# A change to a kernel

A Trainium2 kernel in Tile. Each change is traced through the code before it is run; then its result is given, and at the end why.

## The reference

~~~python
import numpy as np
import jax
import jax.numpy as jnp
def _softmax(x, axis=-1):
    return jax.nn.softmax(x, axis=axis)
def _gelu(x):
    return jax.nn.gelu(x, approximate=True)
def _silu(x):
    return jax.nn.silu(x)
def _sigmoid(x):
    return jax.nn.sigmoid(x)
def _layernorm(x, axis=-1, eps=1e-05):
    m = jnp.mean(x, axis=axis, keepdims=True)
    v = jnp.var(x, axis=axis, keepdims=True)
    return (x - m) / jnp.sqrt(v + eps)
def _scatter_add(tgt, idx, src, axis=0):
    return tgt.at[idx].add(src)
def _segment_sum(src, seg, n):
    return jax.ops.segment_sum(src, seg, n)
kernel_name = 'mk_seq_postln_d1_jaxref_r4_1a40e1'
def setup_inputs(seed: int=0):
    np.random.seed(seed)
    _w = jnp.asarray
    def _L0_attn_setup():
        import jax, jax.numpy as jnp
        import numpy as np
        import math
        B, N, E, D = (4, 2048, 256, 64)
        key = jax.random.key(seed)
        kx, kq, kk, kv, ko = jax.random.split(key, 5)
        x = jax.random.normal(kx, (B, N, E), dtype=jnp.float32)
        wq = jnp.sign(jax.random.normal(kq, (D, E), dtype=jnp.float32)) / math.sqrt(E)
        wk = jnp.sign(jax.random.normal(kk, (D, E), dtype=jnp.float32)) / math.sqrt(E)
        wv = jnp.sign(jax.random.normal(kv, (D, E), dtype=jnp.float32)) / math.sqrt(E)
        wo = jnp.sign(jax.random.normal(ko, (E, D), dtype=jnp.float32)) / math.sqrt(D)
        return {'x': x, 'wq': wq, 'wk': wk, 'wv': wv, 'wo': wo}
    _L0_attn_in = _L0_attn_setup()
    def _L0_ffn_setup():
        import jax, jax.numpy as jnp
        import numpy as np
        D_IN, D_HID = (256, 1024)
        def _ternary(key, shape):
            return jax.random.randint(key, shape, -1, 2).astype(jnp.float32)
        def _tlin(x, w, s):
            return jnp.einsum('bsi,oi->bso', x, w) * s
        key = jax.random.key(seed)
        ks = jax.random.split(key, 12)
        inv = lambda fan: 1.0 / np.sqrt(fan).astype(np.float32)
        return {'x': jax.random.normal(ks[0], (4, 512, D_IN), dtype=jnp.float32), 'w1_w': _ternary(ks[1], (D_HID, D_IN)), 'w1_s': jax.random.uniform(ks[2], (D_HID,), dtype=jnp.float32) * inv(D_IN), 'w2_w': _ternary(ks[3], (D_HID, D_IN)), 'w2_s': jax.random.uniform(ks[4], (D_HID,), dtype=jnp.float32) * inv(D_IN), 'h1_w': _ternary(ks[5], (D_HID, D_HID)), 'h1_s': jax.random.uniform(ks[6], (D_HID,), dtype=jnp.float32) * inv(D_HID), 'h2_w': _ternary(ks[7], (D_HID, D_HID)), 'h2_s': jax.random.uniform(ks[8], (D_HID,), dtype=jnp.float32) * inv(D_HID), 'w3_w': _ternary(ks[9], (D_IN, D_HID)), 'w3_s': jax.random.uniform(ks[10], (D_IN,), dtype=jnp.float32) * inv(D_HID)}
    _L0_ffn_in = _L0_ffn_setup()
    _d = {'L0_attn_x': _L0_attn_in['x'], 'L0_attn_wq': _L0_attn_in['wq'], 'L0_attn_wk': _L0_attn_in['wk'], 'L0_attn_wv': _L0_attn_in['wv'], 'L0_attn_wo': _L0_attn_in['wo'], 'L0_ffn_w1_w': _L0_ffn_in['w1_w'], 'L0_ffn_w1_s': _L0_ffn_in['w1_s'], 'L0_ffn_w2_w': _L0_ffn_in['w2_w'], 'L0_ffn_w2_s': _L0_ffn_in['w2_s'], 'L0_ffn_h1_w': _L0_ffn_in['h1_w'], 'L0_ffn_h1_s': _L0_ffn_in['h1_s'], 'L0_ffn_h2_w': _L0_ffn_in['h2_w'], 'L0_ffn_h2_s': _L0_ffn_in['h2_s'], 'L0_ffn_w3_w': _L0_ffn_in['w3_w'], 'L0_ffn_w3_s': _L0_ffn_in['w3_s']}
    _x0 = _d['L0_attn_x']
    _d['L0_attn_x'] = jax.random.normal(jax.random.fold_in(jax.random.key(seed), 1), (1, 4096, 256), dtype=_x0.dtype)
    del _x0
    return _d
def reference(L0_attn_x, L0_attn_wq, L0_attn_wk, L0_attn_wv, L0_attn_wo, L0_ffn_w1_w, L0_ffn_w1_s, L0_ffn_w2_w, L0_ffn_w2_s, L0_ffn_h1_w, L0_ffn_h1_s, L0_ffn_h2_w, L0_ffn_h2_s, L0_ffn_w3_w, L0_ffn_w3_s):
    def _L0_attn_ref(x, wq, wk, wv, wo):
        import jax, jax.numpy as jnp
        import numpy as np
        import math
        B, N, E, D = (4, 2048, 256, 64)
        Q = jnp.einsum('bne,de->bnd', x, wq)
        K = jnp.einsum('bne,de->bnd', x, wk)
        V = jnp.einsum('bne,de->bnd', x, wv)
        energy = jnp.einsum('bnd,bne->bde', K, V)
        context = jnp.einsum('bnd,bde->bne', Q, energy)
        context = context * jnp.asarray(math.sqrt(3.0 / D), dtype=context.dtype)
        out = jnp.einsum('bnd,ed->bne', context, wo)
        return out
    def _L0_ffn_ref(x, w1_w, w1_s, w2_w, w2_s, h1_w, h1_s, h2_w, h2_s, w3_w, w3_s):
        import jax, jax.numpy as jnp
        import numpy as np
        D_IN, D_HID = (256, 1024)
        def _ternary(key, shape):
            return jax.random.randint(key, shape, -1, 2).astype(jnp.float32)
        def _tlin(x, w, s):
            return jnp.einsum('bsi,oi->bso', x, w) * s
        h = jax.nn.silu(_tlin(x, w1_w, w1_s)) * _tlin(x, w2_w, w2_s)
        h = jax.nn.gelu(_tlin(h, h1_w, h1_s), approximate=False)
        h = jax.nn.gelu(_tlin(h, h2_w, h2_s), approximate=False)
        return _tlin(h, w3_w, w3_s)
    x = L0_attn_x
    x = _layernorm(x + _L0_attn_ref(x, L0_attn_wq, L0_attn_wk, L0_attn_wv, L0_attn_wo), axis=-1)
    x = _layernorm(x + _L0_ffn_ref(x, L0_ffn_w1_w, L0_ffn_w1_s, L0_ffn_w2_w, L0_ffn_w2_s, L0_ffn_h1_w, L0_ffn_h1_s, L0_ffn_h2_w, L0_ffn_h2_s, L0_ffn_w3_w, L0_ffn_w3_s), axis=-1)
    return x
_drawn_inputs = setup_inputs
def setup_inputs(seed=0):
    import zlib
    import numpy as np
    out = dict(_drawn_inputs(seed))
    spreads = {}
    factors = {'L0_ffn_w1_w': 8.0,
     'L0_ffn_w1_s': 8.0,
     'L0_ffn_w2_w': 8.0,
     'L0_ffn_w2_s': 8.0,
     'L0_ffn_h1_w': 8.0,
     'L0_ffn_h1_s': 8.0,
     'L0_ffn_h2_w': 8.0,
     'L0_ffn_h2_s': 8.0,
     'L0_ffn_w3_w': 8.0,
     'L0_ffn_w3_s': 8.0}
    for name, (base, spread) in spreads.items():
        noise = np.random.default_rng([zlib.crc32(name.encode()), seed]).standard_normal(out[name].shape)
        drawn = base * np.exp(spread * noise) if base else spread * noise
        out[name] = jnp.asarray(drawn.astype(out[name].dtype))
    for name, factor in factors.items():
        out[name] = (out[name] * factor).astype(out[name].dtype)
    return out
~~~

## The kernel

This version passes the check below. Parts that the changes do not touch are left out, as marked.

~~~python
import functools
import math
from collections import deque
from contextlib import ExitStack
import concourse.bass as bass
import concourse.tile as tile
from concourse import mybir
from concourse.masks import make_identity
from concourse._compat import with_exitstack
F32 = mybir.dt.float32
FR = mybir.dt.float32r
BF = mybir.dt.bfloat16
I32 = mybir.dt.int32
AF = mybir.ActivationFunctionType
ALU = mybir.AluOpType
AX = mybir.AxisListType
PSUM = bass.MemoryType.PSUM
DRAM = bass.MemoryType.DRAM
P = 128
B = 32
NTOK = 4096
E = 256
D = 64
H = 1024
T = 512
NT = NTOK // T
NP = NT // 2
NS = T // P
KE = E // P
KH = H // P
HK = KH // 2
EPS = 1e-5
WARM = 6
CSCALE = math.sqrt(3.0 / D)
SPREAD = 2.0**5
S1, S2, S3, S4, A11, A12, A22 = range(7)
AGAIN = [getattr(mybir.EngineType, e) for e in ("Activation", "PE", "DVE", "SP")]
@with_exitstack
def block_kernel(ctx: ExitStack, tc: tile.TileContext, a: dict, out: bass.AP):
    nc = tc.nc
    cp = ctx.enter_context(tc.tile_pool(name="const", bufs=1))
    def const(name, shape, dt=F32):
        return cp.tile(shape, dt, tag=name, name=name)
# ... lines 44 to 53 left out
    eps = const("eps", [P, 1])
    m2hi = const("m2hi", [P, E], FR)
    m2lo = const("m2lo", [P, E], FR)
    flag = const("flag", [1, 1], I32)
    def rstd_of(pool, mv, tag, n=NS):
        r = pool.tile([P, NS], F32, tag=f"r{tag}", name=f"r{tag}")
        nc.vector.tensor_scalar(r[:, :n], mv[:, :n, 1], EPS, None, ALU.add)
        nc.gpsimd.tensor_tensor(r[:, :n], r[:, :n], mhalf[:, :n], ALU.pow)
        return r
    fast = ExitStack()
    fast.enter_context(tc.manual_schedule())
    dp = fast.enter_context(tc.tile_pool(name="dram", bufs=1, space=DRAM))
    bp = fast.enter_context(tc.tile_pool(name="banks", bufs=1, space=PSUM))
    wp = fast.enter_context(tc.tile_pool(name="weights", bufs=1))
    p1 = fast.enter_context(tc.tile_pool(name="one", bufs=1))
    p2 = fast.enter_context(tc.tile_pool(name="two", bufs=2))
    p3 = fast.enter_context(tc.tile_pool(name="three", bufs=3))
    bank = [bp.tile([P, T], F32, tag=f"bank{i}", name=f"bank{i}") for i in range(8)]
# ... lines 72 to 75 left out
    def weight(name, shape):
        return wp.tile(shape, FR, tag=name, name=name)
    w1 = weight("w1", [P, KE, H])
    w2 = weight("w2", [P, KE, H])
    w3 = weight("w3", [P, KH, E])
    wq = weight("wq", [P, KE, P])
    stacks = weight("stk", [P, NT, T])
    stk = [stacks[:, t, :] for t in range(NT)]
    fb = [wp.tile([P, HK, T], F32, tag=f"f{i}", name=f"f{i}") for i in range(6)]
    ops = [(weight(f"hi{i}", [P, HK, T]), weight(f"lo{i}", [P, HK, T])) for i in range(3)]
    xT = wp.tile([P, 2, KE, T], F32, tag="xT", name="xT")
    sw = [
        dp.tile([7, 2, P, HK, T // 2], F32, tag=f"sw{i}", name=f"sw{i}") for i in range(2)
    ]
    x2 = {}
    def load_x(t):
        x = p2.tile([P, NS, E], F32, tag="x", name=f"x{t}")
        for g in range(NS // 2):
            c = slice(2 * g, 2 * g + 2)
            nc.sync.dma_start(out=x[:, c, :], in_=a["x"][t][:, c, :])
        return x
    def attention_out(t):
        ps = []
        for g in range(NS // 2):
            po = aux[g].rearrange("p (j e) -> p j e", j=2)
            for j in range(2):
                q = stk[t][:, (2 * g + j) * P : (2 * g + j + 1) * P]
                nc.tensor.matmul(po[:, j, :], q, m2hi, start=True, stop=False)
                nc.tensor.matmul(po[:, j, :], q, m2lo, start=False, stop=True)
            ps.append(po)
        return ps
    def norm_stats(us, mv, s0):
        st = p2.tile([P, 2, 6], F32, tag="bn", name="bn")
        for j, u in enumerate(us):
            nc.vector.bn_stats(st[:, j, :], u)
        for j in range(len(us)):
            nc.vector.bn_aggr(mv[:, s0 + j, :], st[:, j, :])
    def attend_norm(t, x, ps, pool):
        mv = p2.tile([P, NS, 2], F32, tag="mv1", name=f"mv1_{t}")
        y = pool.tile([P, NS, E], F32, tag=f"x2_{t // 2 % 2}", name=f"x2_{t}", bufs=2)
        r = {}
        x2[t] = y
        def add(g, j=slice(0, 2)):
            u = x[:, 2 * g : 2 * g + 2, :][:, j, :]
            nc.vector.tensor_tensor(u, u, ps[g][:, j, :], ALU.add)
        def stats(g):
            norm_stats([x[:, 2 * g + j, :] for j in range(2)], mv, 2 * g)
        def root(g):
            r[g] = rstd_of(p2, mv[:, 2 * g : 2 * g + 2, :], "a", 2)
        def norm(s, engine=nc.vector):
            engine.tensor_scalar(
                y[:, s, :], x[:, s, :], mv[:, s, 0:1],
                r[s // 2][:, s % 2 : s % 2 + 1], ALU.subtract, ALU.mult,
            )
        def norm_on_act(minus):
            for s in range(NS):
                nc.scalar.activation(
                    y[:, s, :], x[:, s, :], AF.Identity, bias=minus[:, s : s + 1], scale=1.0
                )
                nc.scalar.activation(
                    y[:, s, :], y[:, s, :], AF.Identity, scale=r[s // 2][:, s % 2 : s % 2 + 1]
                )
        def minus_mean():
            m = p2.tile([P, NS], F32, tag="mm", name=f"mm{t}")
            nc.vector.tensor_scalar(m, mv[:, :, 0], -1.0, None, ALU.mult)
            return m
        norm.on_act = norm_on_act, minus_mean
        return add, stats, root, norm
    def turn_on_pe(t, slot):
        hi, lo = slot
        j = t % 2
        def turn(s0, s1):
            for k in range(KE):
                for s in range(s0, s1):
                    nc.tensor.transpose(
                        aux[k][:, s * P : (s + 1) * P], x2[t][:, s, k * P : (k + 1) * P], ident
                    )
        def split(s0, s1):
            c = slice(s0 * P, s1 * P)
            for k in range(KE):
                h = hi[:, 2 * j + k, c]
                nc.scalar.copy(h, aux[k][:, c])
                nc.vector.tensor_tensor(
                    lo[:, 2 * j + k, c], aux[k][:, c], h.bitcast(F32), ALU.subtract
                )
        return turn, split
    moves = deque()
    def move_blocks(t, x):
        n = P // B
        for k in range(KE):
            c = xT[:, t % 2, k, :].rearrange("p (s t) -> p s t", s=NS)
            for i in range(n):
                for q in range(n):
                    moves.append(
                        functools.partial(
                            (nc.sync, nc.gpsimd)[len(moves) % 2].dma_start,
                            out=c[i * B : (i + 1) * B, :, q * B : (q + 1) * B],
                            in_=x[q * B : (q + 1) * B, :, k * P + i * B : k * P + (i + 1) * B],
                        )
                    )
    def move(n):
        for _ in range(min(n, len(moves))):
            moves.popleft()()
    taken = [1]
    def next_slot():
        s = ops[taken[0] % 3]
        taken[0] += 1
        return s
    def convert(src):
        hi, lo = next_slot()
        for h in range(2):
            c = slice(2 * h, 2 * h + 2)
            nc.scalar.copy(hi[:, c, :], src[:, c, :])
            nc.vector.tensor_tensor(
                lo[:, c, :], src[:, c, :], hi[:, c, :].bitcast(F32), ALU.subtract
            )
        return hi, lo
    MOVES = 14
    FILL = {2: 2.0, 3: 4.0, 4: 1.5, 5: 3.5}
    PLACE = {A11: (0, 0), A12: (HK, 0), A22: (HK, T)}
    ORDER = [A11, A12, S2, S1, S3, A22, S4]
    wanted = deque((p, layer, m, h) for p in range(NP) for layer in range(2) for m in ORDER for h in range(2))
    held = deque()
    HELD = 5
    def block(layer, m, h):
        k0, o0 = PLACE[m]
        c = slice(o0 + h * T // 2, o0 + (h + 1) * T // 2)
        return a[f"h{layer + 1}"][:, k0 : k0 + HK, c]
    copies = deque((layer, m, h) for layer in range(2) for m in PLACE for h in range(2))
    products = [0]
    COPY = (1, 2, *range(8, 14), *range(15, 19))
    def copy():
        layer, m, h = copies.popleft()
        nc.sync.dma_start(out=sw[layer][m, h], in_=block(layer, m, h))
    def fetch(most=HELD):
        while wanted and len(held) < most:
            p, layer, m, h = wanted.popleft()
            w = p1.tile([P, HK, T // 2], FR, tag="ws", name=f"ws{m}", bufs=HELD)
            if p == 0 and m in PLACE:
                nc.gpsimd.dma_start(out=w, in_=block(layer, m, h))
            else:
                nc.sync.dma_start(out=w.bitcast(F32), in_=sw[layer][m, h])
            held.append(w)
    def product(ps, part, start):
        for h in range(2):
            w = held.popleft()
            for o in range(2):
                for k in range(HK):
                    for i in range(2):
                        nc.tensor.matmul(
                            ps[2 * h + o], w[:, k, o * P : (o + 1) * P], part[i][:, k, :],
                            start=start and k == 0 and i == 0, stop=k == HK - 1 and i == 1,
                            skip_group_check=True,
                        )
        fetch()
        products[0] += 1
        if products[0] in COPY:
            copy()
        move(MOVES)
    def plus(dst, u, v, op=ALU.add, engine=nc.vector):
        engine.tensor_tensor(dst, u, v, op)
    background = deque()
    owed = [0.0]
    checks_due = [0]
    for_act = deque()
    def fill(us):
        if checks_due[0] > 0:
            checks_due[0] -= 1
            check_job()
            if not isinstance(us, list):
                us -= 1.4
        if isinstance(us, list):
# ... lines 248 to 251 left out
        while background and owed[0] > 0:
            cost, job = background.popleft()
            owed[0] -= cost
            job()
        if not background:
            owed[0] = 0.0
    def square_layer(xb, first, sc, tail, spare, ahead=None):
        ba, bb, bc, bd, b5, b6 = xb
        def gelu(dst, src, o):
            nc.scalar.activation(dst, src, AF.Gelu, scale=sc[:, o : o + 1])
        def both(h):
            c = slice(2 * h, 2 * h + 2)
            plus(ba[:, c], bb[:, c], ba[:, c], ALU.subtract)
            plus(b5[:, c], bd[:, c], ba[:, c], ALU.subtract)
        def c11(o):
            plus(b6[:, o], b6[:, o], be[o])
            gelu(b6[:, o], b6[:, o], o)
        def c22(o):
            plus(bb[:, o], bb[:, o], be[o])
            gelu(bb[:, o], bb[:, o], HK + o)
        def c12(o):
            plus(ba[:, o], ba[:, o], be[o])
            gelu(ba[:, o], ba[:, o], o)
        both(0)
        product(al, first[0], True)
        tail()
        both(1)
        t2 = convert(b5)
        for h in range(2):
            c = slice(2 * h, 2 * h + 2)
            plus(bb[:, c], bd[:, c], bb[:, c], ALU.subtract)
        for o in range(HK):
            nc.scalar.copy(b6[:, o], al[o])
        product(be, first[1], True)
        t1 = convert(ba)
        for h in range(2):
            c = slice(2 * h, 2 * h + 2)
            plus(bc[:, c], bc[:, c], b5[:, c], ALU.subtract)
        for o in range(HK):
            c11(o)
        product(al, t2, False)
        t3 = convert(bb)
        fill(spare[2])
        for o in range(HK):
            nc.scalar.copy(ba[:, o], al[o])
        product(be, t1, True)
        t4 = convert(bc)
        fill(spare[3])
        if for_act:
            for_act.popleft()()
        product(al, t3, False)
        x22 = convert(bd)
        fill(spare[4])
        for o in range(HK):
            nc.scalar.copy(bb[:, o], al[o])
        if for_act:
            for_act.popleft()()
        for o in range(HK):
            c22(o)
        product(al, t4, False)
        n1 = convert(b6)
        fill(spare[5])
        for o in range(HK):
            gelu(b5[:, o], al[o], HK + o)
        product(be, x22, False)
        n2 = convert(b5)
        if ahead:
            ahead(bb)
        for o in range(3):
            c12(o)
        return (b6, ba, b5, bb, bc, bd), (n1, n2), functools.partial(c12, 3)
    att = ExitStack()
    q1 = att.enter_context(tc.tile_pool(name="att1", bufs=1))
    q2 = att.enter_context(tc.tile_pool(name="att2", bufs=2))
    wkv = q1.tile([P, KE, P], F32, tag="wkv", name="wkv")
    wo = q1.tile([D, E], F32, tag="wo", name="wo")
    es = q1.tile([D, 2, D], F32, tag="es", name="es")
    warm = q1.tile([P, T], BF, tag="warm", name="warm")
    nc.vector.memset(warm, 0.0)
    zero = q1.tile([P, P], FR, tag="zero", name="zero")
    nc.vector.tensor_copy(zero, warm[:, :P])
    nc.scalar.dma_start(out=wkv, in_=a["wkv"])
    xt = [fb[t // 2][:, 2 * (t % 2) : 2 * (t % 2) + 2, :] for t in range(NT)]
    last = {}
    for t in range(NT):
        for c in (slice(0, T // 2), slice(T // 2, T)) if t == 0 else (slice(0, T),):
            queue = nc.scalar if t == 1 else nc.sync
            last[t] = queue.dma_start(out=xt[t][:, :, c], in_=a["xt"][t][:, :, c])
    make_identity(nc, ident)
    nc.gpsimd.memset(mhalf, -0.5)
    nc.gpsimd.memset(ones, 1.0)
    nc.gpsimd.memset(row, 1.0)
    nc.gpsimd.memset(eps, EPS)
    nc.scalar.activation(once, mhalf[:, :1], AF.Silu)
    nc.scalar.dma_start(out=wo, in_=a["wo"])
    def raw_blocks(layer, k, raw, queue=nc.sync):
        w = a[f"h{layer + 1}"]
        for j in range(2):
            d = queue.dma_start(
                out=raw[:, 2 * j : 2 * j + 2, :].rearrange("p b o -> p (b o)"),
                in_=w[:, k + j * HK, :],
            )
        return d
    def sums(layer, k, raw):
        a11, a21, a12, a22 = (raw[:, i, :].bitcast(F32) for i in range(4))
        if layer == 0 and k < 2:
            so = [
                p1.tile([P, HK, T // 2], FR, tag="ws", name=f"so{layer}", bufs=HELD)
                .rearrange("p k o -> p (k o)").rearrange("p (m o) -> p m o", m=2)
                for _ in range(2)
            ]
        else:
            so = [
                p1.tile([P, 2, T], FR, tag="so", name=f"so{layer}", bufs=2) for _ in range(2)
            ]
        v = [s[:, i, :] for s in so for i in range(2)]
        def store(i):
            nc.gpsimd.dma_start(
                out=sw[layer][2 * i : 2 * i + 2, :, :, k, :].rearrange("m h p o -> p m h o"),
                in_=so[i].bitcast(F32).rearrange("p m (h o) -> p m h o", h=2),
            )
        def first():
            plus(v[0], a21, a22)
            plus(v[1], v[0].bitcast(F32), a11, ALU.subtract)
            store(0)
        def second():
            plus(v[2], a11, a21, ALU.subtract)
            plus(v[3], a12, v[1].bitcast(F32), ALU.subtract)
            store(1)
        return first, second
    xTr = xT.rearrange("p j k t -> p (j k) t")
    raws = fb[4], fb[5], xTr, fb[3]
    xs = {}
    last["raw0"] = raw_blocks(0, 0, raws[0])
    last["raw1"] = raw_blocks(0, 1, raws[1])
    for name, dst in (("s1", s1), ("s2", s2)):
        nc.sync.dma_start(out=dst, in_=a[name])
    xs[0] = load_x(0)
    def after(name, dst, t):
        tc.add_manual_dep(
            nc.gpsimd.dma_start(out=dst, in_=a[name]).ins, last[t].ins.name,
            mybir.DependencyInfo(mybir.DependencyClass.Sync, mybir.DependencyReason.DATA),
            reason="after what is needed first",
        )
    after("wq", wq, 4)
    after("w1", w1, "raw1")
    nc.gpsimd.dma_start(out=w2, in_=a["w2"])
    xs[1] = load_x(1)
    for name, dst in (("hs1", hs1), ("hs2", hs2)):
        nc.sync.dma_start(out=dst, in_=a[name])
    nc.sync.dma_start(out=s3, in_=a["s3"].partition_broadcast(P))
    last["raw2"] = raw_blocks(0, 2, raws[2])
    turn_of_acc = [5]
    def acc():
        turn_of_acc[0] += 1
        return bank[(turn_of_acc[0] - 1) % 6]
    pw = acc()
    for _ in range(WARM):
        nc.tensor.matmul(pw, warm[:, :P], warm, start=True, stop=True)
    for _ in range(WARM):
        nc.tensor.matmul(pw[:, :P], zero, zero, start=True, stop=True)
    pe = aux[0][:, :D]
    xh, xl, kv, pq = {}, {}, {}, {}
    def keys_values(t):
        x = xt[t]
        hi, lo = ops[t % 6 // 2]
        c = slice(2 * (t % 2), 2 * (t % 2) + 2)
        xh[t], xl[t] = hi[:, c, :], lo[:, c, :]
        pk = acc().rearrange("p (s c) -> p s c", s=NS)
        for s in range(NS):
            for k in range(KE):
                nc.tensor.matmul(
                    pk[:, s, :], x[:, k, s * P : (s + 1) * P], wkv[:, k, :],
                    start=(k == 0), stop=(k == KE - 1),
                )
        kv[t] = q2.tile([P, NS, P], F32, tag="kv", name=f"kv{t}")
        nc.scalar.copy(xh[t], x)
        nc.scalar.copy(kv[t], pk)
        nc.vector.tensor_tensor(xl[t], x, xh[t].bitcast(F32), ALU.subtract)
    def energy(t):
        for s in range(NS):
            nc.tensor.matmul(
                pe[:D], kv[t][:, s, :D], kv[t][:, s, D:P],
                start=(t == 0 and s == 0), stop=(t == NT - 1 and s == NS - 1),
            )
    def queries(t, ks=range(KE)):
        if t not in pq:
            pq[t] = acc()
        for k in ks:
            for i, part in enumerate((xh[t], xl[t])):
                nc.tensor.matmul(
                    pq[t], wq[:, k, :], part[:, k, :],
                    start=(k == 0 and i == 0), stop=(k == KE - 1 and i == 1),
                )
    qf = {}
    def stack(t):
        nc.scalar.copy(stk[t], pq[t])
        if t < DIRECT or t >= LATE:
            nc.vector.tensor_tensor(
                stk[t][D:P], pq[t][D:P], stk[t][D:P].bitcast(F32), ALU.subtract
            )
        else:
            if t % 2 or not qf:
                two = p1.tile([P, 2, T], F32, tag="so", name=f"qf{t}", bufs=2)
                qf.update({t + i: two[:, i, :] for i in range(2)})
            nc.scalar.copy(qf[t][D:P], pq[t][D:P])
    def stack_lo(t):
        nc.vector.tensor_tensor(
            stk[t][D:P], qf[t][D:P], stk[t][D:P].bitcast(F32), ALU.subtract
        )
    EARLY = 2
    DIRECT = 3
    LATE = 6
    for t in range(NT):
        keys_values(t)
        if t > 0:
            energy(t - 1)
        if NT - 1 - EARLY <= t < NT - 1:
            queries(t - NT + 1 + EARLY)
            stack(t - NT + 1 + EARLY)
        if t >= NT - 4:
            if t % 2 == 0:
                early = sums(0, t // 2 - 2, raws[t // 2 - 2])
            early[t % 2]()
    queries(2, (0,))
    energy(NT - 1)
    for j in range(2):
        nc.scalar.mul(es[:, j, :], pe[:D, :], CSCALE)
    queries(2, (1,))
    pm = aux[1][:, :E]
    nc.tensor.matmul(pm, es.rearrange("e c d -> e (c d)"), wo, start=True, stop=True)
    nc.scalar.copy(m2hi, pm)
    nc.vector.tensor_tensor(m2lo, pm, m2hi.bitcast(F32), ALU.subtract)
    stack(2)
    queries(3)
    po = attention_out(0)
    stack(3)
    for t in range(4, NT):
        queries(t)
        if t < LATE:
            stack(t)
    add, stats, root, norm = attend_norm(0, xs[0], po, p2)
    for j in range(2):
        add(0, j)
    stats(0)
    root(0)
    for j in range(2):
        add(1, j)
    norm(0)
    norm(1)
    stats(1)
    root(1)
    slot = next_slot()
    turn, split = turn_on_pe(0, slot)
    turn(0, 2)
    split(0, 2)
    norm(2)
    norm(3)
    for t in range(LATE, NT):
        stack(t)
    def gate_products(ps, w, o, slot, j, c=slice(0, T)):
        for k in range(KE):
            for i, part in enumerate(slot):
                nc.tensor.matmul(
                    ps[:, c], w[:, k, o * P : (o + 1) * P], part[:, 2 * j + k, c],
                    start=(k == 0 and i == 0), stop=(k == KE - 1 and i == 1),
                )
    def gate(i, xb):
        j, o = divmod(i, KH)
        pa, pb = ring[i % 3]
        g = xb[2 * (o // HK) + j][:, o % HK]
        nc.scalar.activation(g, pa, AF.Silu, scale=s1[:, o : o + 1])
        nc.vector.scalar_tensor_tensor(g, pb, s2[:, o : o + 1], g, ALU.mult, ALU.mult)
    steps = {}
    xb = (fb[0], fb[1], fb[2], fb[3], fb[4], fb[5])
    for o in range(3):
        for ps, w in zip(ring[o], (w1, w2)):
            gate_products(ps, w, o, slot, 0, slice(0, T // 2))
        if o == 1:
            turn(2, 4)
            split(2, 4)
            for t in range(3, LATE):
                stack_lo(t)
    for o in range(3):
        for ps, w in zip(ring[o], (w1, w2)):
            gate_products(ps, w, o, slot, 0, slice(T // 2, T))
    att.close()
    late = fast.enter_context(tc.tile_pool(name="late", bufs=2))
    po = attention_out(1)
    add, stats, root, norm = attend_norm(1, xs[1], po, p2)
    raw_blocks(0, 3, raws[3])
    nc.gpsimd.dma_start(out=w3, in_=a["w3"])
    gate(0, xb)
    gate(1, xb)
    add(0)
    gate(2, xb)
    add(1)
    for g in range(2):
        stats(g)
        root(g)
    turn, split = turn_on_pe(1, slot)
    for i in range(3, 2 * KH):
        for ps, w in zip(ring[i % 3], (w1, w2)):
            gate_products(ps, w, i % KH, slot, i // KH)
        gate(i, xb)
        if i == 3:
            for s in range(NS):
                norm(s)
        if i == 5:
            turn(0, 4)
            split(0, 4)
        if i in (11, 14):
            t = 2 + i // 14
            steps[t] = attend_norm(t, xs[t], attention_out(t), late)
            steps[t][0](0)
            steps[t][0](1)
        if i == 4:
            first = [convert(xb[0])]
        if i == 8:
            first.append(convert(xb[2]))
        if i in (6, 7, 9, 10):
            if i in (6, 9):
                later = sums(0, i // 3, raws[i // 3])
            later[i % 3]()
        if i == 7:
            raw_blocks(1, 0, xTr, nc.gpsimd)
            xs[2] = load_x(2)
            xs[3] = load_x(3)
        if i in (4, 14):
            fetch(4 if i == 4 else HELD)
        if i == 14:
            raw_blocks(1, 1, stacks[:, 0:4, :], nc.gpsimd)
    later_raws = xTr, stacks[:, 0:4, :]
    def second_sums(k):
        both = []
        def begin():
            both.extend(sums(1, k, later_raws[k % 2]))
            both[0]()
        def end():
            both[1]()
            if k + 2 < HK:
                raw_blocks(1, k + 2, later_raws[k % 2], nc.gpsimd)
        return [(1.4, begin), (1.4, end)]
    CH = 1024
    checks = [(a["wq"], wq, KE * P)] + [
        (a[n], w, w.shape[1] * w.shape[2]) for n, w in (("w1", w1), ("w2", w2), ("w3", w3))
    ]
    pieces = [
# ... lines 600 to 602 left out
    ND = len(pieces) + 4
    differ = p1.tile([P, ND], F32, tag="differ", name="differ")
    mag = p1.tile([P, 2], F32, tag="mag", name="mag")
    mag3 = p1.tile([P, 2, 2], F32, tag="mag3", name="mag3")
    magr = p1.tile([P, 2, 2], FR, tag="magr", name="magr")
    def stage(i):
        src, w, c, n = pieces[i]
        st = p1.tile([P, CH], F32, tag="so", name="stage", bufs=2)
        nc.gpsimd.dma_start(out=st[:, :n], in_=src.rearrange("p k o -> p (k o)")[:, c : c + n])
        return st
    def compare(i, st):
        src, w, c, n = pieces[i]
        if w is not None:
            nc.vector.scalar_tensor_tensor(
                st[:, :n], st[:, :n], 0.0,
# ... lines 618 to 623 left out
        if c == 0:
            nc.vector.tensor_reduce(m, st, AX.X, ALU.max, apply_absolute_value=True)
            nc.vector.tensor_scalar(mag3[:, layer, 0:1], m, 1.0, None, ALU.mult)
            nc.vector.tensor_scalar(mag3[:, layer, 1:2], m, 3.0, None, ALU.mult)
# ... lines 628 to 631 left out
            )
        sg = stacks[:, 0:2, :].rearrange("p t q -> p (t q)")
        nc.scalar.sign(sg, st)
        nc.vector.scalar_tensor_tensor(
            st, sg.bitcast(F32), m, st, ALU.mult, ALU.not_equal, accum_out=differ[:, i : i + 1]
        )
    mvo = p1.tile([P, NT * NS, 2], F32, tag="mvo", name="mvo")
    def last_products(i, part, s):
        ps = (al, be)[i // 2][s]
        k0 = (0, HK, HK, 0)[i]
        for k in range(HK):
            for q in range(2):
                nc.tensor.matmul(
                    ps[:, :E], part[q][:, k, s * P : (s + 1) * P], w3[:, k0 + k, :],
                    start=i % 2 == 0 and k == 0 and q == 0,
                    stop=i % 2 == 1 and k == HK - 1 and q == 1, skip_group_check=True,
                )
    def scaled(t, s):
        ps = (al, be)[t % 2][s]
        d = p2.tile([P, E], F32, tag="d", name=f"d{t}", bufs=4)
        nc.vector.tensor_tensor(d, ps[:, :E], s3, ALU.mult)
        return d
    def take(t, s, engine=nc.gpsimd):
        y = x2[t]
        engine.tensor_tensor(y[:, s, :], y[:, s, :], scaled(t, s), ALU.add)
    def out_norm(t):
        y = x2[t]
        r = {}
        def root(ss):
            norm_stats([y[:, s, :] for s in ss], mvo[:, t * NS : (t + 1) * NS, :], ss[0])
            rs = rstd_of(
                p3, mvo[:, t * NS + ss[0] : t * NS + ss[-1] + 1, :], "o", len(ss)
            )
            r.update({s: rs[:, i : i + 1] for i, s in enumerate(ss)})
        def norm(s, engine=nc.vector):
            engine.tensor_scalar(
                y[:, s, :], y[:, s, :], mvo[:, t * NS + s, 0:1], r[s],
                ALU.subtract, ALU.mult,
            )
        def store(s0, s1, queue=nc.sync):
            queue.dma_start(out=out[t][:, s0:s1, :], in_=y[:, s0:s1, :])
        return root, norm, store
    def end_jobs(t, engine=nc.gpsimd, queue=nc.gpsimd):
        root, norm, store = out_norm(t)
        def half(s):
            root([s, s + 1])
            for i in (s, s + 1):
                norm(i, engine)
            if s:
                store(0, NS, queue)
        return [(1.3, functools.partial(half, s)) for s in (0, 2)]
    def attend_jobs(t, on_act=False):
        add, stats, root, norm = steps[t]
        def half(g):
            stats(g)
            root(g)
            if on_act:
                if g:
                    norms, minus = norm.on_act
                    for_act.append(functools.partial(norms, minus()))
                return
            for s in (2 * g, 2 * g + 1):
                norm(s, nc.gpsimd)
        def turn(s):
            for i in (s, s + 1):
                nc.vector.transpose(xs[t][:, i, :], x2[t][:, i, :])
            if s:
                move_blocks(t, xs[t])
                if on_act:
                    move(len(moves))
# ... lines 702 to 706 left out
    def next_check():
        i = next_check.done
        if len(staged) == 2 or (staged and staged[-1][0] == len(pieces) - 1):
            compare(*staged.popleft())
        if next_check.done < len(pieces):
            staged.append((i, stage(i)))
            next_check.done += 1
    next_check.done = 0
    check_job = next_check
    most = p1.tile([P, 4], F32, tag="most", name="most")
    low, high, fine, some = (most[:, i : i + 1] for i in range(4))
    ok = p1.tile([P, NT * NS], F32, tag="ok", name="ok")
    def bounds(step):
        if step == 0:
            nc.vector.tensor_reduce(some, mvo[:, : (NT - 2) * NS, 1], AX.X, ALU.max)
        if step == 1:
            nc.tensor.transpose(aux[0][:1, :P], some, ident)
            nc.vector.tensor_reduce(most[:1, 3:4], aux[0][:1, :P], AX.X, ALU.max)
        if step == 2:
            nc.tensor.matmul(aux[1][:, :1], row, most[:1, 3:4], start=True, stop=True)
            nc.vector.tensor_scalar(low, aux[1][:, :1], 1.0 / SPREAD, None, ALU.mult)
            nc.vector.tensor_scalar(high, aux[1][:, :1], SPREAD, None, ALU.mult)
        if step == 3:
            assert next_check.done == len(pieces) and not staged
            nc.vector.tensor_reduce(some, differ, AX.X, ALU.add)
            nc.vector.tensor_scalar(fine, some, 0.0, None, ALU.is_le)
            n = (NT - 2) * NS
            within(ok[:, :n], mvo[:, :n, 1], fine)
    def within(dst, var, so_far):
        nc.vector.tensor_scalar(dst, var, low, so_far, ALU.is_ge, ALU.mult)
        nc.vector.scalar_tensor_tensor(dst, var, high, dst, ALU.is_le, ALU.mult)
    called = [0]
    def ask(n):
        n = min(n, len(pieces) + 2 - called[0])
        checks_due[0] += n
        called[0] += n
    made = {}
    def ahead(src):
        hi, lo = made[2] = stacks[:, :HK, :], stacks[:, HK:, :]
        for h in range(2):
            c = slice(2 * h, 2 * h + 2)
            nc.scalar.copy(hi[:, c, :], src[:, c, :])
            nc.gpsimd.tensor_tensor(
                lo[:, c, :], src[:, c, :], hi[:, c, :].bitcast(F32), ALU.subtract
            )
    for p in range(NP):
        ta, tb = 2 * p, 2 * p + 1
        if p > 0:
            first = []
            ask(1)
            for i in range(2 * KH):
                for ps, w in zip(ring[i % 3], (w1, w2)):
                    gate_products(ps, w, i % KH, slot, i // KH)
                if i == 0:
# ... lines 761 to 768 left out
                if i in (4, 8):
                    first.append(convert(xb[0 if i == 4 else 2]))
                if p + 1 < NP and i in (6, 11):
                    t = ta + 2 + int(i == 11)
                    steps[t] = attend_norm(
                        t, xs[t], attention_out(t), (p2, late)[(p + 1) % 2]
                    )
                    steps[t][0](0)
# ... lines 777 to 782 left out
        if p + 1 < NP:
            (a0, a1), (a2, a3) = attend_jobs(ta + 2, p == 0)
            (b0, b1), (b2, b3) = attend_jobs(tb + 2, p == 0)
            if p == 0:
# ... lines 787 to 789 left out
                ]
            else:
                background.extend((a0, a1, b0, b1, a2, a3, b2, b3))
        tail = lambda: None
        for layer, sc in enumerate((hs1, hs2)):
            if p + layer > 0:
                ask(4 if p else 1)
            if p == NP - 1 and layer == 1:
                background.append((1.4, functools.partial(bounds, 3)))
            xb, first, tail = square_layer(
                xb, first, sc, tail, spare[layer],
                ahead if p == NP - 1 and layer == 1 else None,
            )
        while background:
# ... lines 804 to 824 left out
        if p + 2 < NP:
            xs[ta + 4] = load_x(ta + 4)
            xs[tb + 4] = load_x(tb + 4)
        slot = made[4]
        xb = (xb[4], xb[5], xb[0], xb[2], xb[3], xb[1])
        background.extend(end_jobs(ta))
        background.extend(end_jobs(tb))
    def minus_mean(t, ss):
        nm = p3.tile([P, 2], F32, tag="minus", name="minus")
        n = t * NS + ss[0]
        nc.vector.tensor_scalar(
            nm[:, : len(ss)], mvo[:, n : n + len(ss), 0], -1.0, None, ALU.mult
        )
        return [nm[:, i : i + 1] for i in range(len(ss))]
    def norm_on_act(t, s, minus, r):
        y = x2[t][:, s, :]
        nc.scalar.activation(y, y, AF.Identity, bias=minus, scale=1.0)
        nc.scalar.activation(y, y, AF.Identity, scale=r)
    def statistics(t, ss):
        norm_stats([x2[t][:, s, :] for s in ss], mvo[:, t * NS : (t + 1) * NS, :], ss[0])
    def roots(t, ss):
        rs = rstd_of(p3, mvo[:, t * NS + ss[0] : t * NS + ss[-1] + 1, :], "o", len(ss))
        return [(m, rs[:, i : i + 1]) for i, m in enumerate(minus_mean(t, ss))]
    def root_on_act(t, s):
        var, r, e = (p3.tile([P, 1], F32, tag=n, name=n) for n in ("var", "rr", "re"))
        mv = mvo[:, t * NS + s, 1:2]
        nc.scalar.activation(r, mv, AF.Sqrt, bias=eps)
        nc.vector.tensor_scalar(var, mv, EPS, None, ALU.add)
        return r, [
            functools.partial(nc.vector.reciprocal, r, r),
            functools.partial(nc.vector.scalar_tensor_tensor, e, r, var, r, ALU.mult, ALU.mult),
            functools.partial(nc.vector.tensor_scalar, e, e, -0.5, 1.5, ALU.mult, ALU.add),
            functools.partial(nc.vector.tensor_tensor, r, r, e, ALU.mult),
        ]
    def store(t, s0, s1):
        nc.sync.dma_start(out=out[t][:, s0:s1, :], in_=x2[t][:, s0:s1, :])
    g, v = nc.gpsimd, nc.vector
    for s in range(NS):
        for i in range(2):
# ... lines 864 to 897 left out
    store(tb, 0, 2)
    n = (NT - 1) * NS
    y, u = x2[tb][:, 2, :], x2[tb][:, 3, :]
    statistics(tb, [2])
# ... lines 902 to 908 left out
    st = p2.tile([P, 2, 6], F32, tag="bn", name="bn")
# ... lines 910 to 920 left out
    pf = bank[7][:1, :1]
    nc.tensor.matmul(pf, some, ones, start=True, stop=True)
    steps3[2]()
    steps3[3]()
    nc.vector.tensor_scalar(flag, pf, float(P), None, ALU.is_lt)
    nc.vector.tensor_scalar(u, u, mvo[:, n + 3, 0:1], r, ALU.subtract, ALU.mult)
    store(tb, 3, 4)
    differs = nc.values_load(
        flag, engines=AGAIN, min_val=0, max_val=1,
        skip_runtime_bounds_check_because="0 or 1: a comparison's result",
    )
    fast.close()
    with tc.If(differs > 0, label="again"):
        general(tc, a, out, locals())
def general(tc, a, out, c):
    nc = tc.nc
    with (
        tc.tile_pool(name="gw", bufs=1) as wp,
        tc.tile_pool(name="gp", bufs=2) as p2,
        tc.tile_pool(name="gacc", bufs=6, space=PSUM) as acc,
        tc.tile_pool(name="gaux", bufs=2, space=PSUM) as aux,
    ):
        def weight(name):
            w = wp.tile(list(a[name].shape), F32, tag=f"g{name}", name=f"g{name}")
            nc.sync.dma_start(out=w, in_=a[name])
            return w
        wq, w1, w2, h1, h2, w3 = (weight(n) for n in ("wq", "w1", "w2", "h1", "h2", "w3"))
        m2 = wp.tile([P, E], F32, tag="gm2", name="gm2")
        nc.vector.tensor_tensor(
            m2, c["m2hi"].bitcast(F32), c["m2lo"].bitcast(F32), ALU.add
        )
        def layer_norm(dst, u):
            mv = p2.tile([P, 1, 2], F32, tag="gmv", name="gmv")
            st = p2.tile([P, 6], F32, tag="gbn", name="gbn")
            nc.vector.bn_stats(st, u)
            nc.vector.bn_aggr(mv[:, 0, :], st)
            var = p2.tile([P, 1], F32, tag="gvar", name="gvar")
            r = p2.tile([P, 1], F32, tag="gr", name="gr")
            e = p2.tile([P, 1], F32, tag="ge", name="ge")
# ... lines 960 to 966 left out
            nc.vector.tensor_scalar(
                dst, u, mv[:, 0, 0:1], r[:, 0:1], ALU.subtract, ALU.mult
            )
        def products(w, o, src, nk):
            ps = acc.tile([P, T], F32, tag="acc", name="gps")
            for k in range(nk):
                nc.tensor.matmul(
                    ps, w[:, k, o * P : (o + 1) * P], src[:, k, :],
                    start=(k == 0), stop=(k == nk - 1),
                )
            return ps
        def gelu_layer(src, w, sc):
            h = p2.tile([P, KH, T], F32, tag="gh", name="gh")
            for o in range(KH):
                ps = products(w, o, src, KH)
                nc.scalar.activation(h[:, o, :], ps, AF.Gelu, scale=sc[:, o : o + 1])
            return h
        for t in range(NT):
            xt = p2.tile([P, KE, T], F32, tag="gxt", name="gxt")
            x = p2.tile([P, NS, E], F32, tag="gx", name="gx", bufs=1)
            nc.sync.dma_start(out=xt, in_=a["xt"][t])
            nc.sync.dma_start(out=x, in_=a["x"][t])
            q = p2.tile([D, T], F32, tag="gq", name="gq", bufs=1)
            pq = products(wq, 0, xt, KE)
            nc.scalar.copy(q, pq[:D])
            xT = p2.tile([P, KE, T], F32, tag="gxT", name="gxT", bufs=1)
            for s in range(NS):
                po = aux.tile([P, E], F32, tag="aux", name="gpo")
# ... lines 995 to 999 left out
                for k in range(KE):
                    pt = aux.tile([P, P], F32, tag="aux", name="gpt")
                    nc.tensor.transpose(pt, x[:, s, k * P : (k + 1) * P], c["ident"])
                    nc.vector.tensor_copy(xT[:, k, s * P : (s + 1) * P], pt)
            h = p2.tile([P, KH, T], F32, tag="gh", name="gh")
            for o in range(KH):
                pa = products(w1, o, xT, KE)
                pb = products(w2, o, xT, KE)
                g = p2.tile([P, T], F32, tag="gg", name="gg")
# ... lines 1009 to 1014 left out
            y = p2.tile([P, NS, E], F32, tag="gy", name="gy", bufs=1)
            for s in range(NS):
                ps = acc.tile([P, E], F32, tag="acc", name="gpy")
# ... lines 1018 to 1026 left out
def _chunks(w):
    o, i = w.shape
    return w.T.reshape(i // P, P, o).transpose(1, 0, 2)
def kernel(**inputs):
# ... lines 1031 to 1035 left out
    wq, wk, wv, wo = (v[f"attn_w{c}"] for c in "qkvo")
# ... lines 1037 to 1055 left out
    for name, arr in arrays.items():
        arr = np.ascontiguousarray(arr)
        given[f"in_{name}"] = arr
        args[name] = nc.dram_tensor(
            f"in_{name}", arr.shape, mybir.dt.from_np(arr.dtype), kind="ExternalInput"
        ).ap()
    out = nc.dram_tensor("out", (NT, P, NS, E), F32, kind="ExternalOutput").ap()
# ... lines 1063 to 1068 left out
~~~

## The check

Each version is built for the chip and then run in the instruction-level simulator with its race detector on. The run must end, and the outputs must be finite and agree with the reference within bounds. A version can fail by a data race, a semaphore race, a deadlock, NaN or inf, wrong values, a read of memory that it has not written, or a refusal by the build. The simulator fills memory that was never written with NaN and refuses most reads of bytes that still belong to an earlier tile. Tile gives a tile its slot at its first write; tiles of one tag take their slots in the order in which the code first writes them, while other ready work may be reordered; a deadlock over slots is found when the kernel is built.

## Change 1, to the kernel above

~~~diff
--- before.py
+++ after.py
@@ -328,15 +328,12 @@
     es = q1.tile([D, 2, D], F32, tag="es", name="es")
     warm = q1.tile([P, T], BF, tag="warm", name="warm")
     nc.vector.memset(warm, 0.0)
-    zero = q1.tile([P, P], FR, tag="zero", name="zero")
-    nc.vector.tensor_copy(zero, warm[:, :P])
     nc.scalar.dma_start(out=wkv, in_=a["wkv"])
     xt = [fb[t // 2][:, 2 * (t % 2) : 2 * (t % 2) + 2, :] for t in range(NT)]
     last = {}
     for t in range(NT):
         for c in (slice(0, T // 2), slice(T // 2, T)) if t == 0 else (slice(0, T),):
-            queue = nc.scalar if t == 1 else nc.sync
-            last[t] = queue.dma_start(out=xt[t][:, :, c], in_=a["xt"][t][:, :, c])
+            last[t] = nc.sync.dma_start(out=xt[t][:, :, c], in_=a["xt"][t][:, :, c])
     make_identity(nc, ident)
     nc.gpsimd.memset(mhalf, -0.5)
     nc.gpsimd.memset(ones, 1.0)
@@ -383,24 +380,26 @@
     raws = fb[4], fb[5], xTr, fb[3]
     xs = {}
     last["raw0"] = raw_blocks(0, 0, raws[0])
-    last["raw1"] = raw_blocks(0, 1, raws[1])
+    raw_blocks(0, 1, raws[1])
+    xs[0] = load_x(0)
     for name, dst in (("s1", s1), ("s2", s2)):
         nc.sync.dma_start(out=dst, in_=a[name])
-    xs[0] = load_x(0)
     def after(name, dst, t):
+        d = nc.gpsimd.dma_start(out=dst, in_=a[name])
         tc.add_manual_dep(
-            nc.gpsimd.dma_start(out=dst, in_=a[name]).ins, last[t].ins.name,
+            d.ins, last[t].ins.name,
             mybir.DependencyInfo(mybir.DependencyClass.Sync, mybir.DependencyReason.DATA),
             reason="after what is needed first",
         )
-    after("wq", wq, 4)
-    after("w1", w1, "raw1")
-    nc.gpsimd.dma_start(out=w2, in_=a["w2"])
+        return d
+    after("wq", wq, 2)
+    after("w1", w1, "raw0")
+    last["w2"] = nc.gpsimd.dma_start(out=w2, in_=a["w2"])
     xs[1] = load_x(1)
     for name, dst in (("hs1", hs1), ("hs2", hs2)):
         nc.sync.dma_start(out=dst, in_=a[name])
     nc.sync.dma_start(out=s3, in_=a["s3"].partition_broadcast(P))
-    last["raw2"] = raw_blocks(0, 2, raws[2])
+    raw_blocks(0, 2, raws[2])
     turn_of_acc = [5]
     def acc():
         turn_of_acc[0] += 1
@@ -408,15 +407,14 @@
     pw = acc()
     for _ in range(WARM):
         nc.tensor.matmul(pw, warm[:, :P], warm, start=True, stop=True)
-    for _ in range(WARM):
-        nc.tensor.matmul(pw[:, :P], zero, zero, start=True, stop=True)
     pe = aux[0][:, :D]
     xh, xl, kv, pq = {}, {}, {}, {}
+    home = [
+        p1.tile([P, 2, T], F32, tag=tag, name=f"kv_{tag}", bufs=bufs)
+        for tag, bufs in (("ws", HELD), ("so", 2), ("so", 2))
+    ]
     def keys_values(t):
         x = xt[t]
-        hi, lo = ops[t % 6 // 2]
-        c = slice(2 * (t % 2), 2 * (t % 2) + 2)
-        xh[t], xl[t] = hi[:, c, :], lo[:, c, :]
         pk = acc().rearrange("p (s c) -> p s c", s=NS)
         for s in range(NS):
             for k in range(KE):
@@ -424,10 +422,20 @@
                     pk[:, s, :], x[:, k, s * P : (s + 1) * P], wkv[:, k, :],
                     start=(k == 0), stop=(k == KE - 1),
                 )
-        kv[t] = q2.tile([P, NS, P], F32, tag="kv", name=f"kv{t}")
-        nc.scalar.copy(xh[t], x)
+        if t < 2:
+            kv[t] = q2.tile([P, NS, P], F32, tag="kv", name=f"kv{t}")
+        else:
+            kv[t] = home[t // 2 - 1][:, t % 2, :].rearrange("p (s c) -> p s c", s=NS)
         nc.scalar.copy(kv[t], pk)
-        nc.vector.tensor_tensor(xl[t], x, xh[t].bitcast(F32), ALU.subtract)
+    places = [
+        tuple(x[:, 2 * j : 2 * j + 2, :] for x in pair) for pair in ops for j in range(2)
+    ]
+    v3 = w3.rearrange("p k e -> p (k e)").rearrange("p (k q) -> p k q", q=T)
+    places += [(v3[:, :2], v3[:, 2:]), (stacks[:, 4:6, :], stacks[:, 6:, :])]
+    def halves(t):
+        xh[t], xl[t] = places[t]
+        nc.scalar.copy(xh[t], xt[t])
+        nc.vector.tensor_tensor(xl[t], xt[t], xh[t].bitcast(F32), ALU.subtract)
     def energy(t):
         for s in range(NS):
             nc.tensor.matmul(
@@ -451,7 +459,7 @@
                 stk[t][D:P], pq[t][D:P], stk[t][D:P].bitcast(F32), ALU.subtract
             )
         else:
-            if t % 2 or not qf:
+            if t % 2 == 0:
                 two = p1.tile([P, 2, T], F32, tag="so", name=f"qf{t}", bufs=2)
                 qf.update({t + i: two[:, i, :] for i in range(2)})
             nc.scalar.copy(qf[t][D:P], pq[t][D:P])
@@ -459,35 +467,35 @@
         nc.vector.tensor_tensor(
             stk[t][D:P], qf[t][D:P], stk[t][D:P].bitcast(F32), ALU.subtract
         )
-    EARLY = 2
-    DIRECT = 3
+    DIRECT = 2
     LATE = 6
     for t in range(NT):
         keys_values(t)
-        if t > 0:
-            energy(t - 1)
-        if NT - 1 - EARLY <= t < NT - 1:
-            queries(t - NT + 1 + EARLY)
-            stack(t - NT + 1 + EARLY)
-        if t >= NT - 4:
-            if t % 2 == 0:
-                early = sums(0, t // 2 - 2, raws[t // 2 - 2])
-            early[t % 2]()
-    queries(2, (0,))
-    energy(NT - 1)
+        halves(t)
+    early = [*sums(0, 0, raws[0]), *sums(0, 1, raws[1])]
+    early[0]()
+    queries(0)
+    stack(0)
+    early[1]()
+    for t in range(NT):
+        energy(t)
+    early[2]()
+    early[3]()
     for j in range(2):
         nc.scalar.mul(es[:, j, :], pe[:D, :], CSCALE)
-    queries(2, (1,))
+    queries(1)
     pm = aux[1][:, :E]
     nc.tensor.matmul(pm, es.rearrange("e c d -> e (c d)"), wo, start=True, stop=True)
     nc.scalar.copy(m2hi, pm)
     nc.vector.tensor_tensor(m2lo, pm, m2hi.bitcast(F32), ALU.subtract)
+    stack(1)
+    queries(NT - 1)
+    queries(2)
+    po = attention_out(0)
     stack(2)
-    queries(3)
-    po = attention_out(0)
-    stack(3)
-    for t in range(4, NT):
-        queries(t)
+    for t in range(3, NT):
+        if t < NT - 1:
+            queries(t)
         if t < LATE:
             stack(t)
     add, stats, root, norm = attend_norm(0, xs[0], po, p2)
@@ -530,7 +538,7 @@
         if o == 1:
             turn(2, 4)
             split(2, 4)
-            for t in range(3, LATE):
+            for t in range(DIRECT, LATE):
                 stack_lo(t)
     for o in range(3):
         for ps, w in zip(ring[o], (w1, w2)):
~~~

### Trace

1. The diff, hunk by hunk.
- `zero` (SBUF, 512 B per partition, `att1`) and its copy go, and every `xt` load moves to `nc.sync`.
- The loads are reordered. `last["raw1"]` and `last["raw2"]` are dropped, `last["w2"]` is added, and `after` now waits on `last[2]` for `wq` and on `last["raw0"]` for `w1`.
- The `zero` matmuls go. `home` adds one tile on tag `ws` and two on tag `so`.
- `keys_values` puts kv for t>=2 into `home`. The hi/lo split moves to `halves`, with `places` in `ops`, `w3` and `stacks`.
- `qf` pairs start at even t, and `DIRECT` becomes 2.
- The main loop becomes keys and halves, then sums, queries and energies. `queries(7)` comes before `queries(2)`.
- `stack_lo` runs over 2..5.

2. Names. Printed uses of `last` are `last[2]` and `last["raw0"]`, both set before `after` runs. No printed line reads `zero`, `EARLY` or `last["raw1"]` any more. `after` returns `d`, and its `.ins` is used as before.

3. Could the manual waits form a circle? The gpsimd queue holds `wq` until the t=2 load and `w1` until the second `raw0` load. Both are sync-queue loads into `fb[1]` and `fb[4]`, whose bytes have no earlier user. The sync queue up to there takes nothing from gpsimd, so both waits are met.

4. Shapes of `home`. `[P, 2, T]` F32 is 2*512*4 = 4096 B. A `ws` tile `[P, HK, T // 2]` is 4*256*4 = 4096 B, and a `so` tile is 4096 B. No tag grows, and `att1` shrinks. `home[t // 2 - 1][:, t % 2, :]` gives index 0 for t=2,3, index 1 for t=4,5 and index 2 for t=6,7. Each slice of 512 becomes `[P, 4, 128]`, matching `pk`.

5. Do `ws` slots run out? First writes come in this order: `home[0]` at t=2, then two tiles from `sums(0, 0)` and two from `sums(0, 1)`. That is 1+4 = 5 = `HELD`, so none waits for another. At i=4 `fetch(4)` wants four slots. `home[0]` is free after `energy(3)`, and the others after their stores, which were issued earlier on gpsimd. Those stores need only DVE sums of `fb[4]` and `fb[5]`. None of these releases waits on `fetch`, so the fetches proceed.

6. `so` slots, two of them. `home[1]` is first written at t=4 and `home[2]` at t=6. The third is `qf2`, written in `stack(2)` on ScalarE, which needs `energy(4)` and `energy(5)` done. PE runs `energy(0..7)` before `queries(1)`, and none of those needs `stack(2)`. The fourth is `qf4` at t=4, which needs `energy(6)` and `energy(7)`. The next users are `sums(0, 2)` at i=6, after `stack_lo(2..5)` at o==1. The chain is acyclic.

7. `qf` coverage. With DIRECT=2 and LATE=6, `stack` takes the else branch for t=2,3,4,5. t=2 sets qf[2] and qf[3], and t=4 sets qf[4] and qf[5]. The odd trips reuse them. `stack_lo` covers `range(2, 6)`, so every low half that was deferred is completed, before `attention_out(2)` at i=11.

8. PSUM banks. The counter starts at 5, so `pw` is bank 5. Keys t=0..7 take banks 0,1,2,3,4,5,0,1. Then q0 takes 2, q1 takes 3, q7 takes 4, q2 takes 5, q3 takes 0, q4 takes 1, q5 takes 2 and q6 takes 3. Does q5 overwrite a live pq[0]? `stack(0)` stands long before it, and both its readers (the ScalarE copy and the DVE subtract) are issued earlier. q6 follows `stack(1)` in the same way. pq[7] in bank 4 has no later `acc()` on top of it: after q6 the counter stops. `stack(6)` and `stack(7)` precede the first `gate_products`, so whichever of the banks `ring` names, the readers are already in program order ahead of its writes. Tile orders them by tracked access.

9. Accumulation in `pe`. It opens at t=0, s=0 with `start` and closes at t=7, s=3. Nothing else goes to `aux[0]` between. The `queries(0)` group is in bank 2. By the Trainium skill's page on PSUM, `first_mm` clears only its own bank's bits, so the energy sum is untouched. `pm` uses `aux[1]`, then `attention_out(0)` takes both aux tiles after `es` and `m2lo` have read them.

10. `places`. The comprehension gives ops[0] j=0,1, ops[1] j=0,1, ops[2] j=0,1, that is t=0..5, then t=6 and t=7. `w3` is `[P, 8, 256]`, 2048 elements, hence `v3` is `[P, 4, 512]`; its halves are `[P, 2, 512]`, like `xt[t]`. `stacks[:, 4:6, :]` and `stacks[:, 6:, :]` are also `[P, 2, 512]`. All are FR tiles written as FR by ScalarE and DVE, so the matmul operand kind matches the others.

11. Is xh[7]/xl[7] in `stacks` overwritten before it is read? Its writers are `stack(4)`, `stack(5)`, `stack(6)` and `stack(7)`. `queries(NT - 1)` is traced before `stack(2)`, so all four come later and carry a WAR dependency. `stack(0..3)` touch entries 0..3 only. The original loop order would have overwritten it first; the moved `queries(NT - 1)` closes this.

12. Is xh[6]/xl[6] in `w3` overwritten early? `nc.gpsimd.dma_start(out=w3, ...)` comes after `att.close()`, and `queries(6)` is before. Nothing reads w3 as a weight before that load. It is tracked as a write after a PE read.

13. `ops` reuse. `next_slot()` yields ops[1], which holds t=2,3. Its first writer is `split(0, 2)`, after every `queries`. `convert` at i=4 takes ops[2] (t=4,5), later still.

14. `xt[t]` lifetimes. `halves` reads all eight before `gate(0, xb)` writes `fb[0]` and before `raw_blocks(0, 3, raws[3])` refills `fb[3]`. Both are later in trace order. The raw blocks for 0 and 1 sit in `fb[4]` and `fb[5]`, apart from xt, and are read by `early`.

15. Numbers. `queries(2)` is now one call over both k, the same start and stop. `queries(t)` for t=3..6 is guarded by `t < NT - 1`, so 7 runs once. Stacks: 0, 1, 2, then 3..5, then 6 and 7, each once. `early` has four closures and all four are called: v[1] reads v[0] in the same call, and v[3] reads v[1] from an earlier call on the same tiles.

16. Engine order. PE waits in `queries(0)` for xh, xl and wq; ScalarE and DVE get there needing only loads and `pk`. DVE at `early[0]` waits for raw0, and `stack(0)` waits for pq[0]. `keys_values(6)` needs bank 0 freed by the copy of `kv[0]`. `kv` in `q2` has two tiles for two slots. No engine waits on a later item of its own queue.

17. Weighing. No fault appears in the changed regions. The riskiest access is xl[7] and xh[7] living inside `stacks`; the line that closes it is `queries(NT - 1)` ahead of `queries(2)` and all of `stack(4..7)`. The `ws` and `so` tags fit exactly. The forecast is a pass, with leftover doubt about unseen lines that might use a dropped name.

Verdict before the run: it passes the check (chance of passing: 87 in 100).

### Result

The version passed the check.

## Why change 1 passed

A near version produced NaN or inf:

~~~text
NonfiniteError: sw0_117 has 32768 nan elements, 25%
~~~

From that version to this one:

~~~diff
--- before.py
+++ after.py
@@ -428,8 +428,11 @@
             kv[t] = home[t // 2 - 1][:, t % 2, :].rearrange("p (s c) -> p s c", s=NS)
         nc.scalar.copy(kv[t], pk)
+    places = [
+        tuple(x[:, 2 * j : 2 * j + 2, :] for x in pair) for pair in ops for j in range(2)
+    ]
+    v3 = w3.rearrange("p k e -> p (k e)").rearrange("p (k q) -> p k q", q=T)
+    places += [(v3[:, :2], v3[:, 2:]), (stacks[:, 4:6, :], stacks[:, 6:, :])]
     def halves(t):
-        hi, lo = ops[t % 6 // 2]
-        c = slice(2 * (t % 2), 2 * (t % 2) + 2)
-        xh[t], xl[t] = hi[:, c, :], lo[:, c, :]
+        xh[t], xl[t] = places[t]
         nc.scalar.copy(xh[t], xt[t])
         nc.vector.tensor_tensor(xl[t], xt[t], xh[t].bitcast(F32), ALU.subtract)
@@ -457,5 +460,5 @@
             )
         else:
-            if t % 2 or not qf:
+            if t % 2 == 0:
                 two = p1.tile([P, 2, T], F32, tag="so", name=f"qf{t}", bufs=2)
                 qf.update({t + i: two[:, i, :] for i in range(2)})
@@ -465,33 +468,33 @@
             stk[t][D:P], qf[t][D:P], stk[t][D:P].bitcast(F32), ALU.subtract
         )
-    DIRECT = 3
+    DIRECT = 2
     LATE = 6
     for t in range(NT):
         keys_values(t)
-        if t < 6:
-            halves(t)
+        halves(t)
     early = [*sums(0, 0, raws[0]), *sums(0, 1, raws[1])]
     early[0]()
     queries(0)
     stack(0)
-    halves(6)
     early[1]()
     for t in range(NT):
         energy(t)
     early[2]()
+    early[3]()
     for j in range(2):
         nc.scalar.mul(es[:, j, :], pe[:D, :], CSCALE)
     queries(1)
-    stack(1)
-    halves(7)
     pm = aux[1][:, :E]
     nc.tensor.matmul(pm, es.rearrange("e c d -> e (c d)"), wo, start=True, stop=True)
     nc.scalar.copy(m2hi, pm)
     nc.vector.tensor_tensor(m2lo, pm, m2hi.bitcast(F32), ALU.subtract)
+    stack(1)
+    queries(NT - 1)
     queries(2)
+    po = attention_out(0)
     stack(2)
-    po = attention_out(0)
     for t in range(3, NT):
-        queries(t)
+        if t < NT - 1:
+            queries(t)
         if t < LATE:
             stack(t)
@@ -536,5 +539,5 @@
             turn(2, 4)
             split(2, 4)
-            for t in range(3, LATE):
+            for t in range(DIRECT, LATE):
                 stack_lo(t)
     for o in range(3):
~~~

The place easiest to break is the unrolled list `early = [*sums(0, 0, raws[0]), *sums(0, 1, raws[1])]`. Each `sums` returns `first` and `second`, so there are four closures. Each one stores two of the four sum matrices for one `k` into `sw[0]`, and the old loop's `early[t % 2]()` becomes four separate calls. The fourth, `early[3]()`, is `second` for `k` = 1. It alone writes `sw[layer][2 * i : 2 * i + 2, :, :, k, :]` with i = 1, the `k` = 1 quarter of S3 and S4.

The near version calls only `early[0]` to `early[2]`. Its message names `sw0_117` with 32768 NaN elements, 25%. A `fetch` of `sw[layer][m, h]` reads 128 * 4 * 256 = 131072 elements, and one `k` is 128 * 256 = 32768, exactly a quarter. `ORDER` fetches S3 before S4, so the S3 load is the likely first reader.

The rule comes from the code and the check: every `k` of every stored sum needs a writer, and unwritten memory is NaN. This version adds `early[3]()`. `k` = 2 and 3 come from `later[i % 3]()` at i = 6, 7, 9, 10, and A11, A12 and A22 from the weight blocks through `copy()`. In the kernel before the change the loop over t = 4..7 called all four closures.

The trace in hindsight. The forecast was right. Step 15 decided it: "`early` has four closures and all four are called" is exactly what the near version lacks, although step 17 ranked the `stacks` placement as riskier. Step 11 is false in "Its writers are `stack(4)`, `stack(5)`, `stack(6)` and `stack(7)`": `stack_lo(4)` and `stack_lo(5)` also write those entries, and so does `ahead` in the last pair, through `lo = stacks[:, HK:, :]`; every one of these is traced after `queries(NT - 1)`. The slot counts in steps 5 and 6 and the banks in step 8 recount correctly. The pass settles step 17's doubt about unseen uses of dropped names, in the simulator. Behaviour on a chip is not run.

To carry over. When a loop that calls producer closures is unrolled by hand, count the closures returned against the calls made, and map each call to the slice of the DRAM scratch that it alone stores and that a later load reads whole.
